# Rescheduling the distance, similarity and second-degree chain of the top-4 search phase across the ACT and DVE queues

A Trainium2 kernel in raw Bass, reviewed for correctness before it was run.

## The reference

~~~python
import numpy as np
import jax
import jax.numpy as jnp
def _softmax(x, axis=-1):
    return jax.nn.softmax(x, axis=axis)
def _gelu(x):
    return jax.nn.gelu(x, approximate=True)
def _silu(x):
    return jax.nn.silu(x)
def _sigmoid(x):
    return jax.nn.sigmoid(x)
def _layernorm(x, axis=-1, eps=1e-05):
    m = jnp.mean(x, axis=axis, keepdims=True)
    v = jnp.var(x, axis=axis, keepdims=True)
    return (x - m) / jnp.sqrt(v + eps)
def _scatter_add(tgt, idx, src, axis=0):
    return tgt.at[idx].add(src)
def _segment_sum(src, seg, n):
    return jax.ops.segment_sum(src, seg, n)
kernel_name = 'mk_adj_preln_d4_adj_r2_d4a346'
def setup_inputs(seed: int=0):
    np.random.seed(seed)
    _w = jnp.asarray
    def _rec_inputs():
        import jax
        import jax.numpy as jnp
        _gk = jax.random.key(seed)
        x = -0.000929 + 1 * jax.random.normal(jax.random.fold_in(_gk, 1), (4096, 128), jnp.float32)
        _a = jax.random.bernoulli(jax.random.fold_in(_gk, 2), 0.00390625, (4096, 4096))
        _a = jnp.logical_or(_a, jnp.eye(4096, dtype=bool))
        _af = _a.astype(jnp.float32)
        adj = _af
        return (x, adj)
    x, adj = _rec_inputs()
    def _L0_gnn_setup():
        import jax, jax.numpy as jnp
        import numpy as np
        N = 4096
        F_IN = 128
        F_OUT = 128
        BLOCK = 64
        def _graph_pool(out, adj):
            neg = jnp.asarray(jnp.finfo(out.dtype).min, out.dtype)
            def body(_, adj_blk):
                masked = jnp.where(adj_blk[:, :, None] != 0, out[None, :, :], neg)
                return (None, jnp.max(masked, axis=1))
            _, blocks = jax.lax.scan(body, None, adj.reshape(N // BLOCK, BLOCK, N))
            return blocks.reshape(N, out.shape[-1])
        key = jax.random.key(seed)
        k_in, k_adj, k_w, k_b = jax.random.split(key, 4)
        x = jax.random.normal(k_in, (N, F_IN), dtype=jnp.float32)
        adj = (jax.random.uniform(k_adj, (N, N)) < 0.01).astype(jnp.float32)
        adj = adj.at[jnp.arange(N), jnp.arange(N)].set(1.0)
        stdv = 1.0 / np.sqrt(F_OUT)
        weight = jax.random.uniform(k_w, (F_IN, F_OUT), minval=-stdv, maxval=stdv, dtype=jnp.float32)
        bias = jax.random.uniform(k_b, (F_OUT,), minval=-stdv, maxval=stdv, dtype=jnp.float32)
        return {'input': x, 'adj': adj, 'weight': weight, 'bias': bias}
    _L0_gnn_all = _L0_gnn_setup()
    _L0_gnn_in = {k: v for k, v in _L0_gnn_all.items() if k in ('weight', 'bias')}
    del _L0_gnn_all
    def _L1_gnn_setup():
        import jax, jax.numpy as jnp
        import numpy as np
        N = 8192
        F_IN = 128
        F_OUT = 128
        key = jax.random.key(seed)
        k1, k2, k3 = jax.random.split(key, 3)
        x = jax.random.normal(k1, (N, F_IN), dtype=jnp.float32)
        adj = jax.random.uniform(k2, (N, N), dtype=jnp.float32)
        stdv = 1.0 / np.sqrt(F_OUT)
        w = jax.random.uniform(k3, (2 * F_IN, F_OUT), dtype=jnp.float32, minval=-stdv, maxval=stdv)
        return {'input': x, 'adj': adj, 'weight': w}
    _L1_gnn_all = _L1_gnn_setup()
    _L1_gnn_in = {k: v for k, v in _L1_gnn_all.items() if k in ('weight',)}
    del _L1_gnn_all
    def _L2_gnn_setup():
        import jax, jax.numpy as jnp
        import numpy as np
        EPS = 1e-05
        MIN_NORM = 1e-15
        def _norm(x):
            return jnp.maximum(jnp.linalg.norm(x, axis=-1, keepdims=True), MIN_NORM)
        def _artanh(x):
            return jnp.arctanh(jnp.clip(x, -1.0 + EPS, 1.0 - EPS))
        def expmap0(u):
            un = _norm(u)
            return jnp.tanh(un) * u / un
        def logmap0(y):
            yn = _norm(y)
            return _artanh(yn) * y / yn
        def mobius_matvec(W, x):
            mx = x @ W
            xn = _norm(x)
            mxn = _norm(mx)
            res = jnp.tanh(mxn / xn * _artanh(xn)) * mx / mxn
            zero = jnp.all(mx == 0.0, axis=-1, keepdims=True)
            return jnp.where(zero, 0.0, res)
        def mobius_scalar_mul(r, x):
            xn = _norm(x)
            return jnp.tanh(r * _artanh(xn)) * x / xn
        def _clamp_abs(x, eps=1e-10):
            return jnp.where(x >= 0.0, jnp.maximum(x, eps), jnp.minimum(x, -eps))
        key = jax.random.key(seed)
        k1, k2, k3 = jax.random.split(key, 3)
        N, D_IN, D_OUT = (4096, 128, 128)
        AVG_DEG = 64.0
        v = 0.1 * jax.random.normal(k1, (N, D_IN), dtype=jnp.float32)
        X = expmap0(v)
        mask = (jax.random.uniform(k2, (N, N)) < AVG_DEG / N).astype(jnp.float32)
        mask = mask + jnp.eye(N, dtype=jnp.float32)
        A_hat = mask / mask.sum(-1, keepdims=True)
        W = jax.random.uniform(k3, (D_IN, D_OUT), dtype=jnp.float32)
        return {'X': X, 'A_hat': A_hat, 'W': W}
    _L2_gnn_all = _L2_gnn_setup()
    _L2_gnn_in = {k: v for k, v in _L2_gnn_all.items() if k in ('W',)}
    del _L2_gnn_all
    def _L3_gnn_setup():
        import jax, jax.numpy as jnp
        import numpy as np
        def _lap_mul(A, x):
            d = 1.0 / jnp.sqrt(jnp.sum(A, axis=-1))
            return d[:, None] * (A @ (d[:, None] * x))
        key = jax.random.key(seed)
        k1, k2, k3, k4, k5, k6 = jax.random.split(key, 6)
        N, D_IN, D_OUT = (2048, 128, 128)
        x = jax.random.normal(k1, (N, D_IN), dtype=jnp.float32)
        A = jax.random.uniform(k2, (N, N), dtype=jnp.float32)
        s1 = 1.0 / np.sqrt(D_IN)
        W1 = jax.random.uniform(k3, (D_IN, D_OUT), minval=-s1, maxval=s1, dtype=jnp.float32)
        b1 = jax.random.uniform(k4, (D_OUT,), minval=-s1, maxval=s1, dtype=jnp.float32)
        W2 = jax.random.uniform(k5, (D_IN, D_OUT), minval=-s1, maxval=s1, dtype=jnp.float32)
        b2 = jax.random.uniform(k6, (D_OUT,), minval=-s1, maxval=s1, dtype=jnp.float32)
        return {'x': x, 'A': A, 'W1': W1, 'b1': b1, 'W2': W2, 'b2': b2, 'sigma': 1, 'k': 4}
    _L3_gnn_all = _L3_gnn_setup()
    _L3_gnn_in = {k: v for k, v in _L3_gnn_all.items() if k in ('W1', 'b1', 'W2', 'b2')}
    del _L3_gnn_all
    return {'x': x, 'adj': adj, 'L0_gnn_weight': _L0_gnn_in['weight'], 'L0_gnn_bias': _L0_gnn_in['bias'], 'L1_gnn_weight': _L1_gnn_in['weight'], 'L2_gnn_W': _L2_gnn_in['W'], 'L3_gnn_W1': _L3_gnn_in['W1'], 'L3_gnn_b1': _L3_gnn_in['b1'], 'L3_gnn_W2': _L3_gnn_in['W2'], 'L3_gnn_b2': _L3_gnn_in['b2']}
def reference(x, adj, L0_gnn_weight, L0_gnn_bias, L1_gnn_weight, L2_gnn_W, L3_gnn_W1, L3_gnn_b1, L3_gnn_W2, L3_gnn_b2):
    import jax
    import jax.numpy as jnp
    def _L0_gnn_ref(input, adj, weight, bias):
        import jax, jax.numpy as jnp
        import numpy as np
        N = 4096
        F_IN = 128
        F_OUT = 128
        BLOCK = 64
        def _graph_pool(out, adj):
            neg = jnp.asarray(jnp.finfo(out.dtype).min, out.dtype)
            def body(_, adj_blk):
                masked = jnp.where(adj_blk[:, :, None] != 0, out[None, :, :], neg)
                return (None, jnp.max(masked, axis=1))
            _, blocks = jax.lax.scan(body, None, adj.reshape(N // BLOCK, BLOCK, N))
            return blocks.reshape(N, out.shape[-1])
        h = input @ weight
        out = jnp.maximum(adj @ h + bias, 0.0)
        return _graph_pool(out, adj)
    def _L1_gnn_ref(input, adj, weight):
        import jax, jax.numpy as jnp
        import numpy as np
        N = 8192
        F_IN = 128
        F_OUT = 128
        support = adj @ input
        h = jnp.concatenate([input, support], axis=1)
        return h @ weight
    def _L2_gnn_ref(X, A_hat, W):
        import jax, jax.numpy as jnp
        import numpy as np
        EPS = 1e-05
        MIN_NORM = 1e-15
        def _norm(x):
            return jnp.maximum(jnp.linalg.norm(x, axis=-1, keepdims=True), MIN_NORM)
        def _artanh(x):
            return jnp.arctanh(jnp.clip(x, -1.0 + EPS, 1.0 - EPS))
        def expmap0(u):
            un = _norm(u)
            return jnp.tanh(un) * u / un
        def logmap0(y):
            yn = _norm(y)
            return _artanh(yn) * y / yn
        def mobius_matvec(W, x):
            mx = x @ W
            xn = _norm(x)
            mxn = _norm(mx)
            res = jnp.tanh(mxn / xn * _artanh(xn)) * mx / mxn
            zero = jnp.all(mx == 0.0, axis=-1, keepdims=True)
            return jnp.where(zero, 0.0, res)
        def mobius_scalar_mul(r, x):
            xn = _norm(x)
            return jnp.tanh(r * _artanh(xn)) * x / xn
        def _clamp_abs(x, eps=1e-10):
            return jnp.where(x >= 0.0, jnp.maximum(x, eps), jnp.minimum(x, -eps))
        XW = mobius_matvec(W, X)
        sq = jnp.sum(XW * XW, axis=-1, keepdims=True)
        gamma = 2.0 / jnp.maximum(1.0 - sq, EPS)
        nominator = A_hat @ (gamma * XW)
        denominator = _clamp_abs(A_hat @ (gamma - 1.0))
        two_mean = nominator / denominator
        m = mobius_scalar_mul(0.5, two_mean)
        r = A_hat.sum(-1, keepdims=True)
        AXW = mobius_scalar_mul(r, m)
        return expmap0(jax.nn.relu(logmap0(AXW)))
    def _L3_gnn_ref(x, A, W1, b1, W2, b2, sigma, k):
        import jax, jax.numpy as jnp
        import numpy as np
        def _lap_mul(A, x):
            d = 1.0 / jnp.sqrt(jnp.sum(A, axis=-1))
            return d[:, None] * (A @ (d[:, None] * x))
        z = _lap_mul(A, x) @ W1 + b1
        z = jax.nn.leaky_relu(z, negative_slope=0.1)
        sq = jnp.sum(z * z, axis=-1)
        d2 = sq[:, None] + sq[None, :] - 2.0 * (z @ z.T)
        d2 = jnp.maximum(d2, 0.0)
        S = jnp.sqrt(d2 + 1e-10)
        S = jnp.exp(-S / (2.0 * sigma))
        order = jnp.argsort(-S, axis=-1)
        ranks = jnp.argsort(order, axis=-1)
        S = jnp.where(ranks < k, S, 0.0)
        A2 = S + A
        out = _lap_mul(A2, x) @ W2 + b2
        return out
    h = jnp.maximum(_layernorm(x, axis=-1), 0.0)
    x = x + _L0_gnn_ref(h, adj, L0_gnn_weight, L0_gnn_bias)
    h = jnp.maximum(_layernorm(x, axis=-1), 0.0)
    x = x + _L1_gnn_ref(h, adj, L1_gnn_weight)
    h = jnp.maximum(_layernorm(x, axis=-1), 0.0)
    x = x + _L2_gnn_ref(h, adj, L2_gnn_W)
    h = jnp.maximum(_layernorm(x, axis=-1), 0.0)
    x = x + _L3_gnn_ref(h, adj, L3_gnn_W1, L3_gnn_b1, L3_gnn_W2, L3_gnn_b2, 1, 4)
    return x
_drawn_inputs = setup_inputs
def setup_inputs(seed=0):
    import zlib
    import numpy as np
    out = dict(_drawn_inputs(seed))
    spreads = {}
    factors = {'L0_gnn_bias': 5.577,
     'L2_gnn_W': 8.0,
     'L3_gnn_W1': 8.0,
     'L3_gnn_b1': 8.0,
     'L3_gnn_b2': 8.0}
    for name, (base, spread) in spreads.items():
        noise = np.random.default_rng([zlib.crc32(name.encode()), seed]).standard_normal(out[name].shape)
        drawn = base * np.exp(spread * noise) if base else spread * noise
        out[name] = jnp.asarray(drawn.astype(out[name].dtype))
    for name, factor in factors.items():
        out[name] = (out[name] * factor).astype(out[name].dtype)
    return out
~~~

## The kernel before

This version passed the check below.

Parts that the change does not touch are left out, as marked.

~~~python
import numpy as np
import concourse.bass as bass
from concourse import mybir
from contextlib import ExitStack
F32, BF16, F8, I32, U32 = (mybir.dt.float32, mybir.dt.bfloat16, mybir.dt.float8e4, mybir.dt.int32,
                           mybir.dt.uint32)
ALU = mybir.AluOpType
ACT = mybir.ActivationFunctionType
AX = mybir.AxisListType.X
ts, ds = bass.ts, bass.ds
P = 128
G = 4
LN_EPS = 1e-5
BALL_EPS = 1e-5
MIN_NORM = 1e-15
MIN_DENOMINATOR = 1e-10
DISTANCE_EPS = 1e-10
SLOPE = 0.1
TOP = 4
LIST = 16
BASE = 8
MORE = (9, 10, 11, 12, 13, 14, 16)
FLT_MAX = float(np.finfo(np.float32).max)
BALL_CLIP = float(np.float32(1.0) - np.float32(BALL_EPS))
ARTANH_CLIP = float(0.5 * np.log((1.0 + BALL_CLIP) / (1.0 - BALL_CLIP)))
def program(nc, x, adj, w0, b0, w1, w2, w31, b31, w32, b32, out):
    N, F = x.shape
    NT = N // P
    NG = NT // G
    FE = F + 1
    FW = 3 * FE
    BPB = 512 // P
    ctx = ExitStack()
    with ctx:
        def sb(name, shape, dt):
            return ctx.enter_context(nc.sbuf_tensor(name, shape, dt))
        def sem(name):
            return ctx.enter_context(nc.semaphore(name))
        adjT_dram = nc.dram_tensor("adjT_panels", (NT, P, NT * P // 2), BF16).ap()
        feat_dram = nc.dram_tensor("pool_features", (N + 1, F), F32).ap()
        g2_dram = nc.dram_tensor("last_features", (N, F), F32).ap()
        X = sb("X", [P, NT, F], F32)
# ... lines 43 to 63 left out
        W = {k: sb(k, [P, F], F32) for k in ("W0", "W1a", "W1b", "W2", "W31", "W32")}
        B = {k: sb(k, [P, F], F32) for k in ("b0", "b31", "b32")}
# ... lines 66 to 82 left out
        IDX = sb("IDX", [P, NT, LIST], I32)
        idx_now = sb("idx_now", [P, 2, LIST], I32)
        DEG = sb("DEG", [P, NT], F32)
        FOUND = sb("FOUND", [P, NT], F32)
        missing = sb("missing", [P, NT], F32)
        missing_n = sb("missing_n", [P, 1], F32)
        LISTN = sb("LISTN", [P, NT], F32)
# ... lines 90 to 95 left out
        NOROW = sb("NOROW", [P, NT], F32)
        DSTD = sb("DSTD", [P, NT], F32)
        DINV = sb("DINV", [P, NT], F32)
# ... lines 99 to 103 left out
        SQ = sb("SQ", [P, NT], F32)
# ... lines 105 to 108 left out
        SQT = first[0:3, :, :, :].bitcast(BF16).rearrange("p a b i -> p (a b i)")
# ... lines 110 to 112 left out
        TI, S = (spare[:, at + k * 2 * NT * TOP:at + (k + 1) * 2 * NT * TOP].bitcast(dt)
# ... lines 114 to 121 left out
        bank = [ctx.enter_context(nc.psum_tensor(f"bank{i}", [P, 512], F32)) for i in range(8)]
# ... lines 123 to 222 left out
        SPLIT_OF_PREP = {0: 0, 1: 2, 2: 3, 3: 4}
        def part(u, g, k):
            return parts_of[u][:, ds(g * G, G), k * FE:(k + 1) * FE]
        def grp(t, g):
            return t[:, ds(g * G, G)]
        def turns(eng, body, first=0):
# ... lines 229 to 300 left out
        def _(pe):
            pe.wait_ge(s_const, 8)
            pe.wait_ge(s_loaded, 16 * 11)
            def aux(s, g):
                n, m = g + s * NG, g + SPLIT_OF_PREP[s] * NG
                pe.wait_ge(s_norm, n + 1)
                if s:
                    pe.wait_ge(s_side, 1 + (g if s == 1 else NG if s == 2 else g + NG))
                for q in range(G):
                    i = pe.transpose(psT[:, q * P:(q + 1) * P], hn[:, q, :], ident[:, :])
# ... lines 311 to 367 left out
            pe.matmul(psT[0:1, 1:1 + NT], longest[:, 0:1], ident[0:NT, 0:NT], start=True, stop=True)
            pe.matmul(psT[0:1, 1 + NT:1 + 2 * NT], longest[:, 1:2], upto[:, :], start=True, stop=True
                      ).then_inc(s_missing, 1)
            pparts = parts_of[1]
            def tri_chunk(g, q, c):
# ... lines 373 to 376 left out
                pe.matmul(bank[2 + c % 2][:, :], tri[:, :],
                          panel[:, q, c * BPB:(c + 1) * BPB, :].rearrange("p b i -> p (b i)"),
                          start=True, stop=True).then_inc(s_tri, 1)
            def firsts(g, q, last):
                t = g * G + q
                for c in range(NT // BPB):
# ... lines 383 to 393 left out
                    elif q + 1 < G:
                        tri_chunk(g, q + 1, c + 2 - NT // BPB)
                    elif not last:
                        tri_chunk(g + 1, 0, c + 2 - NT // BPB)
            def pool_turn(g, first_group, last):
                for q in range(G):
                    firsts(g, q, last)
                    if q == 2 and not first_group:
                        aux(1, g - 1)
            pe.wait_ge(s_parts, 2 * NG)
            tri_chunk(0, 0, 0)
            tri_chunk(0, 0, 1)
            pool_turn(0, True, False)
            with pe.Fori(1, NG - 1) as g:
                pool_turn(g, False, False)
            pool_turn(NG - 1, False, True)
            def blocks(u, q, j0, j1):
                for j in range(j0, j1):
# ... lines 412 to 433 left out
            def layer(u, ps, s):
                first_products(u, ps, lambda: aux(s - 1, NG - 1))
                with pe.Fori(1, NG) as g:
                    for q in range(G):
                        product(u, g, q, ps)
# ... lines 439 to 443 left out
            def z_aux(g, peeled):
# ... lines 445 to 454 left out
                i.then_inc(s_sqTp, 1)
            first_products(4, 3, lambda: aux(3, NG - 1))
            for q in range(G):
                product(4, 1, q, 3)
            z_aux(0, True)
            with pe.Fori(2, NG) as g:
                for q in range(G):
                    product(4, g, q, 3)
                z_aux(g - 1, False)
            pe.wait_ge(s_sum, 3 * NT + 4)
            def keys(g, first_tile=False):
                for q in range(G):
                    t = g * G + q
                    pe.wait_ge(s_zs, t + 1)
                    for c in range(8):
                        if first_tile and q == 0:
                            if c == 6:
                                z_aux(NG - 1, False)
                            pe.wait_ge(s_zT, c + 1 if c < 6 else NG)
                            pe.wait_ge(s_sqT, c + 1 if c < 6 else NG)
                        pe.wait_ge(s_keyrow, 8 * t + c + 1)
                        o = bank[c]
                        pe.matmul(o[:, :], zs[:, q % 2, :], zT[:, c * 512:(c + 1) * 512], start=True, stop=False)
                        pe.matmul(o[:, :], ones3[:, :], SQT[:, c * 512:(c + 1) * 512], start=False, stop=True
                                  ).then_inc(s_key, 1)
            keys(0, True)
            with pe.Fori(1, NG) as g:
                keys(g)
            pe.wait_ge(s_keyrow, 8 * NT + 8)
            first_products(5, 4, lambda: None)
            with pe.Fori(1, NG) as g:
                for q in range(G):
                    product(5, g, q, 4)
        @block.scalar
        def _(act):
# ... lines 490 to 499 left out
            def side_of(s, g):
                act.wait_ge(s_hw, g + s * NG + 1)
                act.copy(grp(side, g), psV[:, :].rearrange("p (q f) -> p q f", q=G)).then_inc(s_side, 1)
            def part0(u, g):
                act.wait_ge(s_gsc, g + u * NG + 2)
                act.copy(part(u, g, 0), gsc[:, :, :]).then_inc(s_p0, 1)
            def part1(u, g):
                act.wait_ge(s_rem, g + u * NG + 2)
                act.copy(part(u, g, 1), rem[:, :, :]).then_inc(s_p1, 1)
            def split(u, g):
                part0(u, g)
                part1(u, g)
            def turn(g, peeled):
                std_of(0, g)
# ... lines 514 to 517 left out
            split(0, NG - 1)
            def evac_panel(g, q, first_group):
                t = g * G + q
                if not first_group:
                    act.wait_ge(s_stored[q], 16 * g)
                    act.wait_ge(s_code, 8 * (t - G + 1))
                for c in range(4):
                    act.wait_ge(s_tr, 4 * t + c + 1)
                    act.sem_inc(waited["act"], 1)
                    act.activation(panel[:, q, c * 8:(c + 1) * 8, :].rearrange("p b i -> p (b i)"),
                                   bank[2 + c % 2][:, :].bitcast(BF16), ACT.Copy, saturate=False
                                   ).then_inc(s_panel, 1)
            def feat_store(g):
# ... lines 531 to 533 left out
            def turn(g, peeled):
                for q in range(G):
                    evac_panel(g, q, peeled)
                    if q == 1 and not peeled:
                        feat_store(g - 1)
                        part0(1, g - 1)
                    if q == 3 and not peeled:
                        part1(1, g - 1)
            turns(act, turn)
            feat_store(NG - 1)
# ... lines 544 to 546 left out
            def firsts(g, q, c0=0, c1=8):
                t = g * G + q
                for c in range(c0, c1):
                    act.wait_ge(s_tri, 8 * t + c + 1)
                    act.sem_inc(waited["act"], 1)
                    act.activation(first[:, q % 2, c * BPB:(c + 1) * BPB, :].rearrange("p b i -> p (b i)"),
                                   bank[2 + c % 2][:, :], ACT.Relu, saturate=False).then_inc(s_first, 1)
            def after(u, s, g, more=None):
                hT_of(s, g)
# ... lines 556 to 560 left out
            def turn(g, peeled):
                firsts(g, 0)
                if not (peeled or (isinstance(g, int) and g == 1)):
                    part1(2, g - 2)
                firsts(g, 1)
                firsts(g, 2, 0, 4)
# ... lines 567 to 573 left out
                if not peeled:
                    part0(2, g - 1)
            turn(0, True)
            turn(1, False)
            with act.Fori(2, NG) as g:
                turn(g, False)
            part1(2, NG - 2)
            std_of(1, NG - 1)
            after(2, 1, NG - 1)
# ... lines 583 to 592 left out
                act.activation(v[3][:, :], v[2][:, :], ACT.Ln).then_inc(s_ln, 1)
                act.wait_ge(s_targ, g + 1)
                act.activation(v[5][:, :], v[4][:, :], ACT.Tanh).then_inc(s_tanh, 1)
            def turn(g, peeled):
                if not peeled:
                    after(3, 2, g - 1, ball_in)
                std_of(2, g)
            turns(act, turn)
            after(3, 2, NG - 1, ball_in)
            def ball_out(g):
                act.wait_ge(s_ssm, NG + g + 1)
                act.activation(nn[:, :, :], ss[:, :, :], ACT.Sqrt).then_inc(s_nn, 1)
                act.wait_ge(s_ratio, NG + g + 1)
                act.activation(v[3][:, :], v[2][:, :], ACT.Ln).then_inc(s_ln, 1)
                act.wait_ge(s_targ, NG + g + 1)
                act.activation(v[5][:, :], v[4][:, :], ACT.Tanh).then_inc(s_tanh, 1)
            def turn(g, peeled):
                if not peeled:
                    after(4, 3, g - 1)
                ball_out(g)
                std_of(3, g)
            turns(act, turn)
            after(4, 3, NG - 1)
            def z_out(g):
                act.wait_ge(s_zTp, g + 1)
                act.copy(zT[:, ds(g * G * P, G * P)], psT[:, :]).then_inc(s_zT, 1)
                act.wait_ge(s_sqTp, g + 1)
                act.copy(SQT[:, ds(g * G * P, G * P)], psW[0:3, :].bitcast(BF16)[:, 0:G * P]).then_inc(s_sqT, 1)
            with act.Fori(0, NG - 1) as g:
                z_out(g)
            def similarities(g):
                act.wait_ge(s_d2, g + 1)
                act.activation(dist[:, :, :], d2c[:, :, :], ACT.Sqrt, bias=eps_dist[:, 0:1]).then_inc(s_sqrt, 1)
                act.wait_ge(s_sqrt, g + 1)
                act.activation(simil[:, :, :], dist[:, :, :], ACT.Exp, scale=-0.5).then_inc(s_exp, 1)
            def second_std(g):
                act.wait_ge(s_sdeg, g + 1)
                act.activation(sstd[:, :], sdeg[:, :], ACT.Sqrt).then_inc(s_sstd2, 1)
            def last_operand(g):
                act.wait_ge(s_gsc, g + 5 * NG + 2)
                act.dma_start(g2_dram[ds(g * G * P, G * P), :].rearrange("(t p) f -> p t f", p=P),
                              gsc[:, :, 0:F]).then_inc(s_g2, 16)
                part0(5, g)
            act.wait_ge(s_zT, NG - 1)
            act.copy(zs[:, 0, :], zT[:, 0:P]).then_inc(s_zs, 1)
            def turn(g, peeled, last=False):
                for q in range(G):
                    t = g * G + q
                    if not (last and q == G - 1):
                        if not (peeled and q == 0):
                            act.wait_ge(s_key, 8 * t)
                        act.copy(zs[:, (q + 1) % 2, :], zT[:, ts(t + 1, P)]).then_inc(s_zs, 1)
                    act.wait_ge(s_keyused, t + 1)
                    for c in range(8):
                        if peeled and q == 0 and c == 6:
                            z_out(NG - 1)
                        act.wait_ge(s_key, 8 * t + c + 1)
                        act.copy(rows[:, q % 2, c * 512:(c + 1) * 512], bank[c][:, :]).then_inc(s_keyrow, 1)
                    if not peeled:
                        (similarities, second_std, last_operand, lambda h: part1(5, h))[q](g - 1)
            turn(0, True)
            with act.Fori(1, NG - 1) as g:
                turn(g, False)
            turn(NG - 1, False, True)
            similarities(NG - 1)
            second_std(NG - 1)
            last_operand(NG - 1)
            part1(5, NG - 1)
            act.wait_ge(s_g2, 16 * NG)
            with act.Fori(0, NG // 2) as h:
                for r in range(2):
                    g = h * 2 + r
                    act.wait_ge(s_fin, g + 1)
                    act.dma_start(out[ds(g * G * P, G * P), :].rearrange("(t p) f -> p t f", p=P),
                                 fin[:, r, :, :]).then_inc(s_out[r], 16)
            for r in range(2):
                act.wait_ge(s_out[r], 16 * (NG // 2))
        @block.gpsimd
        def _(pool):
            pool.memset(zero_row[:, :], 0.0).then_inc(s_const, 1)
            pool.memset(ident[:, :], 0.0).then_inc(s_const, 1)
            pool.wait_ge(s_const, 2)
            pool.affine_select(out=ident[:, :], in_=ident[:, :], compare_op=ALU.not_equal, fill=1.0, base=0,
                               pattern=[[-1, P]], channel_multiplier=1).then_inc(s_const, 1)
            pool.iota(code_row[:, :], pattern=[[-1, P]], base=P, channel_multiplier=0,
                      allow_small_or_imprecise_dtypes=True)
            pool.iota(block_code[:, :, :], pattern=[[-P, NT], [0, 7]], base=N - P, channel_multiplier=0,
                      allow_small_or_imprecise_dtypes=True)
            pool.iota(parity[:, :], pattern=[[1, NT]], base=0, channel_multiplier=1)
            pool.memset(eps_ln[:, :], LN_EPS)
            pool.memset(eps_dist[:, :], DISTANCE_EPS)
            pool.memset(ones_col[:, :], 1.0)
            pool.memset(ones3[:, :], 1.0)
            pool.memset(gsc[:, :, F:FE], 1.0)
            pool.memset(wide[:, :, :], 0.0).then_inc(s_const, 1)
            pool.wait_ge(s_const, 4)
            pool.tensor_copy(identb[:, :], ident[:, :]).then_inc(s_const, 1)
            pool.tensor_tensor(diag_code[:, :], ident[:, :], code_row[:, :], ALU.mult).then_inc(s_const, 1)
            pool.affine_select(out=tri[:, :], in_=ident[:, :], compare_op=ALU.is_ge, fill=-1.0, base=0,
                               pattern=[[-1, P]], channel_multiplier=1).then_inc(s_const, 1)
            pool.sem_inc(s_rem, 1)
            pool.sem_inc(s_found1, 1)
            for k, (k0, k1) in enumerate(zip((BASE,) + MORE, MORE)):
                pool.memset(level[:, 0, k:k + 1], float(k0))
                pool.memset(level[:, 1, k:k + 1], float(k1 - k0))
            pool.memset(gath[:, :, BASE:LIST, :], 0.0).then_inc(s_const, 1)
            def remainder(u, g):
                pool.wait_ge(s_p0, g + u * NG + 1)
                pool.tensor_tensor(rem[:, :, :], gsc[:, :, :], part(u, g, 0), ALU.subtract).then_inc(s_rem, 1)
# ... lines 702 to 710 left out
            pool.affine_select(out=upto[:, :], in_=upto[:, :], compare_op=ALU.is_ge, fill=0.0, base=0,
                               pattern=[[1, NT]], channel_multiplier=-1).then_inc(s_upto, 1)
            with pool.Fori(0, NG) as g:
                split(0, g)
            def count_lists(g, q):
# ... lines 716 to 722 left out
            def turn(g, peeled):
                if not peeled:
                    pool.wait_ge(s_counted, 2 * g)
                for q in range(G):
                    count_lists(g, q)
                    if q == 0 and not peeled:
                        remainder(1, g - 1)
                    if q == 2 and not peeled:
                        part2(1, g - 1)
                pool.tensor_scalar(list_idx[:, :, :], listed[:, :, :], -1.0, float(N), ALU.mult, ALU.add
                                   ).then_inc(s_list_idx, 1)
                pool.wait_ge(s_list_idx, 2 * g + 1)
                pool.tensor_copy(grp(IDX, g), list_idx[:, :, :]).then_inc(s_list_idx, 1)
                pool.wait_ge(s_list_idx, 2 * g + 2)
            turns(pool, turn)
# ... lines 738 to 741 left out
            def gathers(g, q):
# ... lines 743 to 753 left out
                for k0, k1 in zip((BASE,) + MORE, MORE):
                    with pool.If(longest_list > k0):
                        for k in range(k0, k1):
                            pool.indirect_dma_start(gath[:, q % 2, k, :], None, feat_dram,
                                                    bass.IndirectOffsetOnAxis(idx_now[:, q % 2, k:k + 1], axis=0)
                                                    ).then_inc(s_gath[q % 2], 16)
            def turn(g, peeled):
                for q in range(G):
                    gathers(g, q)
            with pool.Fori(0, NG) as g:
                turn(g, False)
            pool.wait_ge(s_parts, 3 * NG)
            for u in (3, 4, 5):
                with pool.Fori(0, NG) as g:
                    split(u, g)
            pool.wait_ge(s_g2, 16 * NG)
            def last_gathers(g, q):
                t = NT + g * G + q
                pool.wait_ge(s_gath_used, t + 1)
                pool.tensor_copy(idx_now[:, q % 2, 0:TOP], TI[:, ds(g * G + q, 1), :].rearrange("p a k -> p (a k)")
                                 ).then_inc(s_idx, 1)
                pool.wait_ge(s_idx, t + 1)
                pool.sem_inc(waited["pool"], 1)
                for k in range(TOP):
                    pool.indirect_dma_start(gath[:, q % 2, k, :], None, g2_dram,
                                            bass.IndirectOffsetOnAxis(idx_now[:, q % 2, k:k + 1], axis=0)
                                            ).then_inc(s_gath2[q % 2], 16)
            with pool.Fori(0, NG) as g:
                for q in range(G):
                    last_gathers(g, q)
        @block.vector
        def _(dve):
            V = [t[:, :] for t in v]
# ... lines 787 to 793 left out
            dve.tensor_scalar(upto[:, :], parity[:, :], -16.0, 16.0, ALU.mult, ALU.add).then_inc(s_upto, 1)
            def per_row(t2, width=F):
                return t2.unsqueeze(2).to_broadcast([P, G, width])
            def bias3(k):
# ... lines 798 to 818 left out
            def operand(s, g):
# ... lines 820 to 823 left out
                if s == 3:
                    dve.tensor_tensor(gsc[:, :, 0:F], ps, per_row(grp(DINV, g)), ALU.mult).then_inc(s_gsc, 1)
                else:
                    dve.tensor_copy(gsc[:, :, 0:F], ps).then_inc(s_gsc, 1)
            def turn(g, peeled):
                if not peeled:
                    dve.wait_ge(s_norm, g)
                    dve.wait_ge(s_hTp, g)
                dve.tensor_copy(xg[:, :, :], grp(X, g)).then_inc(s_x, 1)
                normalise(0, g)
                if not peeled:
# ... lines 835 to 841 left out
            LSTEPS = 5
# ... lines 843 to 870 left out
            def layer0_out(g):
                dve.wait_ge(s_agg, (g + 1) * G + 2)
                dve.tensor_copy(grp(DEG, g), agg[:, :, F]).then_inc(s_y, 1)
                gsc_free(1, g)
                if isinstance(g, int) and g == 0:
                    pass
                else:
                    dve.wait_ge(s_feat, 16 * g)
                dve.tensor_tensor(tmp[:, :, :], agg[:, :, 0:F], bias3("b0"), ALU.add).then_inc(s_post, 1)
# ... lines 880 to 884 left out
            def turn(g, peeled):
# ... lines 886 to 891 left out
                dve.sem_inc(waited["dve"], 1)
                dve.tensor_reduce(grp(FOUND, g), found[:, :, :], axis=AX, op=ALU.add).then_inc(s_counted, 1)
                dve.tensor_reduce(grp(LISTN, g), found[:, :, NT:NT + LIST], axis=AX, op=ALU.add
                                  ).then_inc(s_counted, 1)
            turns(dve, turn)
# ... lines 897 to 919 left out
            with dve.If(short > 0):
                CH = N // 64
                feats = rows[:, :, :].rearrange("p a (j f) -> p (a j) f", f=F)
                with dve.Fori(0, NT) as t:
                    dve.memset(general_acc[:, :], 0.0).then_inc(s_gen, 1)
                    with dve.Fori(0, CH) as c:
# ... lines 926 to 964 left out
            def pool_floor(g):
                dve.wait_ge(s_gath_used, (g + 1) * G + 2)
                dve.tensor_tensor(agg[:, :, 0:F], tmp[:, :, :], grp(wide, g), ALU.max).then_inc(s_post, 1)
                dve.wait_ge(s_post, 2 * NG + g * 3 + 1)
            def pool_post(g):
                c = Count(2 * NG + g * 3 + 1)
                dve.tensor_tensor(agg[:, :, 0:F], agg[:, :, 0:F], per_row(grp(NOROW, g)), ALU.add).then_inc(s_post, 1)
                dve.wait_ge(s_post, c.up())
                dve.tensor_tensor(xg[:, :, :], grp(X, g), agg[:, :, 0:F], ALU.add).then_inc(s_x, 1)
                dve.tensor_tensor(grp(X, g), grp(X, g), agg[:, :, 0:F], ALU.add).then_inc(s_post, 1)
                dve.wait_ge(s_post, c.up())
                normalise(1, g)
# ... lines 977 to 979 left out
            def part2(g):
                dve.wait_ge(s_p1, g + 2 * NG + 1)
                dve.tensor_tensor(part(2, g, 2), rem[:, :, :], part(2, g, 1), ALU.subtract).then_inc(s_parts, 1)
            def turn(g, peeled, second=False):
                firsts_max(g, 0, 0)
                if not peeled:
# ... lines 986 to 1004 left out
                if not peeled:
                    remainder(g - 1)
            turn(0, True)
            turn(1, False, True)
            with dve.Fori(2, NG) as g:
                turn(g, False)
            pooled(NG - 1, G - 1)
            pool_floor(NG - 1)
# ... lines 1013 to 1022 left out
            ASTEPS = 17
# ... lines 1024 to 1052 left out
            ISTEPS = 26
            def operand_ball(g):
# ... lines 1055 to 1083 left out
                for _i in range(ISTEPS - c.k):
                    dve.sem_inc(s_hyp, 1)
                dve.tensor_tensor(gsc[:, :, 0:F], psW[:, :].rearrange("p (q f) -> p q f", q=G), per_row(V[9]),
                                  ALU.mult).then_inc(s_gsc, 1)
                dve.wait_ge(s_gsc, g + 3 * NG + 2)
            def turn(g, peeled):
# ... lines 1090 to 1095 left out
                dve.wait_ge(s_side, g + 2)
                dve.tensor_tensor(tmp[:, :, :], agg[:, :, 0:F], grp(side, g), ALU.add).then_inc(s_post, 1)
                dve.wait_ge(s_post, c.up())
                dve.tensor_tensor(xg[:, :, :], grp(X, g), tmp[:, :, :], ALU.add).then_inc(s_x, 1)
                dve.tensor_tensor(grp(X, g), grp(X, g), tmp[:, :, :], ALU.add).then_inc(s_post, 1)
                dve.wait_ge(s_post, c.up())
                normalise(2, g)
# ... lines 1103 to 1106 left out
            OSTEPS = 40
            def ball_out(g):
# ... lines 1109 to 1112 left out
                dve.wait_ge(s_hyp, c.up())
                dve.tensor_tensor(tmp[:, :, :], agg[:, :, 0:F], per_row(V[15]), ALU.mult).then_inc(s_hyp, 1)
                dve.wait_ge(s_hyp, c.up())
                for q in range(G):
# ... lines 1117 to 1128 left out
                dve.wait_ge(s_hyp, c.up())
                dve.tensor_tensor(V[6], V[6], grp(DEG, g), ALU.mult).then_inc(s_hyp, 1)
                dve.wait_ge(s_hyp, c.up())
                dve.tensor_scalar(V[6], V[6], 0.5, ARTANH_CLIP, ALU.mult, ALU.min).then_inc(s_hyp, 1)
# ... lines 1133 to 1147 left out
                dve.wait_ge(s_hyp, c.up())
                dve.tensor_tensor(tmp[:, :, :], tmp[:, :, :], per_row(V[8]), ALU.mult).then_inc(s_hyp, 1)
                dve.wait_ge(s_hyp, c.up())
                assert c.k <= OSTEPS, c.k
                for _i in range(OSTEPS - c.k):
                    dve.sem_inc(s_hyp, 1)
            def turn(g, peeled):
# ... lines 1155 to 1157 left out
                    operand(3, g - 1)
                dve.wait_ge(s_sum, (g + NG + 1) * G + 4)
                ball_out(g)
                c = Count(7 * NG + g)
                dve.tensor_tensor(xg[:, :, :], grp(X, g), tmp[:, :, :], ALU.add).then_inc(s_x, 1)
                dve.tensor_tensor(grp(X, g), grp(X, g), tmp[:, :, :], ALU.add).then_inc(s_post, 1)
                dve.wait_ge(s_post, c.up())
                normalise(3, g)
            turns(dve, turn)
            operand(3, NG - 1)
            def turn(g, peeled):
                for q in range(G):
                    take_product((g + 2 * NG) * G + q, q)
                dve.wait_ge(s_sum, (g + 2 * NG + 1) * G + 4)
                if not peeled:
                    dve.wait_ge(s_zTp, g)
                    dve.wait_ge(s_sqTp, g)
                c = Count(8 * NG + g * 12)
                dve.tensor_tensor(tmp[:, :, :], agg[:, :, 0:F], per_row(grp(DINV, g)), ALU.mult).then_inc(s_post, 1)
                dve.wait_ge(s_post, c.up())
                dve.tensor_tensor(tmp[:, :, :], tmp[:, :, :], bias3("b31"), ALU.add).then_inc(s_post, 1)
                dve.wait_ge(s_post, c.up())
                dve.scalar_tensor_tensor(xg[:, :, :], tmp[:, :, :], SLOPE, tmp[:, :, :], ALU.mult, ALU.max).then_inc(s_z, 1)
                dve.wait_ge(s_z, g + 1)
                for q in range(G):
                    dve.scalar_tensor_tensor(relu_junk[:, q, :], xg[:, q, :], 1.0, xg[:, q, :], ALU.mult,
                                             ALU.mult, accum_out=sqg[:, q:q + 1]).then_inc(s_post, 1)
                    dve.wait_ge(s_post, c.up())
                dve.tensor_copy(grp(SQ, g), sqg[:, :]).then_inc(s_post, 1)
                dve.wait_ge(s_post, c.up())
                dve.tensor_scalar(sqh[:, :], sqg[:, :], -0.5, None, ALU.mult).then_inc(s_post, 1)
                dve.wait_ge(s_post, c.up())
                dve.tensor_copy(sqp[:, :, 0], sqh[:, :]).then_inc(s_post, 1)
                dve.wait_ge(s_post, c.up())
                dve.tensor_tensor(sqr[:, :], sqh[:, :], sqp[:, :, 0], ALU.subtract).then_inc(s_post, 1)
                dve.wait_ge(s_post, c.up())
                dve.tensor_copy(sqp[:, :, 1], sqr[:, :]).then_inc(s_post, 1)
                dve.wait_ge(s_post, c.up())
                dve.tensor_tensor(sqp[:, :, 2], sqr[:, :], sqp[:, :, 1], ALU.subtract).then_inc(s_post, 1)
                dve.wait_ge(s_post, c.up())
                assert c.k == 12
                dve.sem_inc(s_sqp, 1)
            turns(dve, turn)
            def distances(g):
                dve.wait_ge(s_keyused, (g + 1) * G + 2)
                dve.scalar_tensor_tensor(d2[:, :, :], top_v[:, :, 0:TOP], -2.0, per_row(grp(SQ, g), TOP),
                                         ALU.mult, ALU.add).then_inc(s_topi, 1)
                dve.tensor_copy(grp(TI, g), top_i[:, :, 0:TOP]).then_inc(s_topi, 1)
                dve.wait_ge(s_topi, 2 * (g + 1))
                dve.tensor_scalar(d2c[:, :, :], d2[:, :, :], 0.0, None, ALU.max).then_inc(s_d2, 1)
            def second_degree(g):
                dve.wait_ge(s_exp, g + 1)
                dve.tensor_copy(grp(S, g), simil[:, :, :]).then_inc(s_w, 1)
                dve.tensor_reduce(ssum[:, :], simil[:, :, :], axis=AX, op=ALU.add).then_inc(s_w, 1)
                dve.wait_ge(s_w, 2 * (g + 1))
                dve.tensor_tensor(sdeg[:, :], ssum[:, :], grp(DEG, g), ALU.add).then_inc(s_sdeg, 1)
            def scaled_rows(g):
                dve.wait_ge(s_sstd2, g + 1)
                dve.reciprocal(sinv[:, :], sstd[:, :]).then_inc(s_sinv, 1)
                dve.wait_ge(s_sinv, 2 * g + 1)
                dve.tensor_copy(grp(D2INV, g), sinv[:, :]).then_inc(s_sinv, 1)
                dve.wait_ge(s_sinv, 2 * g + 2)
                gsc_free(5, g)
                if not (isinstance(g, int) and g == 0):
                    dve.wait_ge(s_g2, 16 * g)
                dve.tensor_tensor(gsc[:, :, 0:F], grp(side, g), per_row(sinv[:, :]), ALU.mult).then_inc(s_gsc, 1)
            def turn(g, first_group, second_group=False):
                for q in range(G):
                    t = g * G + q
                    dve.wait_ge(s_keyrow, 8 * (t + 1) + 8)
                    dve.sem_inc(waited["dve"], 1)
                    dve.max(top_v[:, q, :], rows[:, q % 2, :]).then_inc(s_top, 1)
                    dve.wait_ge(s_top, t + 1)
                    dve.sem_inc(waited["dve"], 1)
                    dve.max_index(top_i[:, q, :], top_v[:, q, :], rows[:, q % 2, :]).then_inc(s_keyused, 1)
                    if q == 0 and not first_group:
                        second_degree(g - 1)
                    if q == 1 and not first_group:
                        scaled_rows(0 if second_group else g - 1)
                distances(g)
            turn(0, True)
            turn(1, False, True)
            with dve.Fori(2, NG) as g:
                turn(g, False)
            second_degree(NG - 1)
            scaled_rows(NG - 1)
            def last(g, r, peeled):
                LS = 4 + 1 + G * (TOP - 1) + 1
                c = Count(g * 16)
                dve.tensor_copy(sg[:, :, :], grp(S, g)).then_inc(s_last, 1)
                dve.wait_ge(s_last, c.up())
                for q in range(G):
                    t = g * G + q
                    take_product((g + 3 * NG) * G + q, q)
                    dve.wait_ge(s_sum, (g + 3 * NG) * G + q + 5)
                    dve.wait_ge(s_gath2[q % 2], 16 * TOP * (g * 2 + q // 2 + 1))
                    for k in range(TOP - 1):
                        dve.scalar_tensor_tensor(agg[:, q, 0:F], gath[:, q % 2, k, :], sg[:, q, k:k + 1],
                                                 agg[:, q, 0:F], ALU.mult, ALU.add).then_inc(s_last, 1)
                        dve.wait_ge(s_last, c.up())
                    dve.scalar_tensor_tensor(agg[:, q, 0:F], gath[:, q % 2, TOP - 1, :], sg[:, q, TOP - 1:TOP],
                                             agg[:, q, 0:F], ALU.mult, ALU.add).then_inc(s_gath_used, 1)
                dve.wait_ge(s_gath_used, NT + (g + 1) * G + 2)
                dve.tensor_tensor(tmp[:, :, :], agg[:, :, 0:F], per_row(grp(D2INV, g)), ALU.mult).then_inc(s_last, 1)
                dve.wait_ge(s_last, c.up())
                dve.tensor_tensor(tmp[:, :, :], tmp[:, :, :], bias3("b32"), ALU.add).then_inc(s_last, 1)
                dve.wait_ge(s_last, c.up())
                if not peeled:
                    dve.wait_ge(s_out[r], 8 * (g - r))
                dve.tensor_tensor(fin[:, r, :, :], grp(X, g), tmp[:, :, :], ALU.add).then_inc(s_last, 1)
                dve.wait_ge(s_last, c.up())
                assert c.k == 16, c.k
                dve.sem_inc(s_fin, 1)
            last(0, 0, True)
            last(1, 1, True)
            with dve.Fori(1, NG // 2) as h:
                last(h * 2, 0, False)
                last(h * 2 + 1, 1, False)
_INS = ['x', 'adj', 'L0_gnn_weight', 'L0_gnn_bias', 'L1_gnn_weight', 'L2_gnn_W', 'L3_gnn_W1', 'L3_gnn_b1',
        'L3_gnn_W2', 'L3_gnn_b2']
def kernel(**inputs):
    import concourse.bacc as bacc
    from concourse.bass_utils import run_bass_kernel_spmd as run
    nc = bacc.Bacc("TRN2", target_bir_lowering=False, num_devices=1)
    arrays, args = {}, []
    for name in _INS:
        a = np.ascontiguousarray(inputs[name])
        arrays[f"in_{name}"] = a
        args.append(nc.dram_tensor(f"in_{name}", a.shape, mybir.dt.from_np(a.dtype), kind="ExternalInput").ap())
    out = nc.dram_tensor("out_x", inputs['x'].shape, F32, kind="ExternalOutput").ap()
    program(nc, *args, out)
    return run(nc, [arrays], core_ids=[0]).results[0]["out_x"]
~~~

## The change

The nearest-neighbour phase finds the four largest keys per row, turns them into similarities, and builds the scaled operand for the last graph product. The small per-group steps used to run on DVE in three places: at the end of the group's own turn, and after the first and the second `max_index` of the next group. The change spreads them over the next group's four row tiles. Each DVE step is issued behind a long `max` or `max_index`, each ACT step falls after a row copy, and `last_operand` and `part1(5, ...)` trail by two groups.

~~~diff
--- before.py
+++ after.py
@@ -634,9 +634,9 @@
                               gsc[:, :, 0:F]).then_inc(s_g2, 16)
                 part0(5, g)
             act.wait_ge(s_zT, NG - 1)
             act.copy(zs[:, 0, :], zT[:, 0:P]).then_inc(s_zs, 1)
-            def turn(g, peeled, last=False):
+            def turn(g, peeled, second_group=False, last=False):
                 for q in range(G):
                     t = g * G + q
                     if not (last and q == G - 1):
                         if not (peeled and q == 0):
@@ -648,13 +648,23 @@
                             z_out(NG - 1)
                         act.wait_ge(s_key, 8 * t + c + 1)
                         act.copy(rows[:, q % 2, c * 512:(c + 1) * 512], bank[c][:, :]).then_inc(s_keyrow, 1)
                     if not peeled:
-                        (similarities, second_std, last_operand, lambda h: part1(5, h))[q](g - 1)
+                        if q == 1:
+                            similarities(g - 1)
+                            if not second_group:
+                                last_operand(g - 2)
+                        if q == 2 and not second_group:
+                            part1(5, g - 2)
+                        if q == 3:
+                            second_std(g - 1)
             turn(0, True)
-            with act.Fori(1, NG - 1) as g:
+            turn(1, False, second_group=True)
+            with act.Fori(2, NG - 1) as g:
                 turn(g, False)
-            turn(NG - 1, False, True)
+            turn(NG - 1, False, last=True)
+            last_operand(NG - 2)
+            part1(5, NG - 2)
             similarities(NG - 1)
             second_std(NG - 1)
             last_operand(NG - 1)
             part1(5, NG - 1)
@@ -1199,49 +1209,65 @@
                 dve.sem_inc(s_sqp, 1)
             turns(dve, turn)
             def distances(g):
                 dve.wait_ge(s_keyused, (g + 1) * G + 2)
-                dve.scalar_tensor_tensor(d2[:, :, :], top_v[:, :, 0:TOP], -2.0, per_row(grp(SQ, g), TOP),
-                                         ALU.mult, ALU.add).then_inc(s_topi, 1)
                 dve.tensor_copy(grp(TI, g), top_i[:, :, 0:TOP]).then_inc(s_topi, 1)
                 dve.wait_ge(s_topi, 2 * (g + 1))
                 dve.tensor_scalar(d2c[:, :, :], d2[:, :, :], 0.0, None, ALU.max).then_inc(s_d2, 1)
-            def second_degree(g):
+            def take_similarities(g):
                 dve.wait_ge(s_exp, g + 1)
                 dve.tensor_copy(grp(S, g), simil[:, :, :]).then_inc(s_w, 1)
                 dve.tensor_reduce(ssum[:, :], simil[:, :, :], axis=AX, op=ALU.add).then_inc(s_w, 1)
+            def second_degree(g):
                 dve.wait_ge(s_w, 2 * (g + 1))
                 dve.tensor_tensor(sdeg[:, :], ssum[:, :], grp(DEG, g), ALU.add).then_inc(s_sdeg, 1)
-            def scaled_rows(g):
+            def second_inverse(g):
                 dve.wait_ge(s_sstd2, g + 1)
                 dve.reciprocal(sinv[:, :], sstd[:, :]).then_inc(s_sinv, 1)
+            def scaled_rows(g, first_group=False):
                 dve.wait_ge(s_sinv, 2 * g + 1)
                 dve.tensor_copy(grp(D2INV, g), sinv[:, :]).then_inc(s_sinv, 1)
-                dve.wait_ge(s_sinv, 2 * g + 2)
                 gsc_free(5, g)
-                if not (isinstance(g, int) and g == 0):
+                if not first_group:
                     dve.wait_ge(s_g2, 16 * g)
                 dve.tensor_tensor(gsc[:, :, 0:F], grp(side, g), per_row(sinv[:, :]), ALU.mult).then_inc(s_gsc, 1)
             def turn(g, first_group, second_group=False):
+                before = 0 if second_group else g - 1
                 for q in range(G):
                     t = g * G + q
                     dve.wait_ge(s_keyrow, 8 * (t + 1) + 8)
+                    if q == 0 and not first_group:
+                        dve.wait_ge(s_topi, 2 * before + 1)
                     dve.sem_inc(waited["dve"], 1)
                     dve.max(top_v[:, q, :], rows[:, q % 2, :]).then_inc(s_top, 1)
+                    if not first_group:
+                        if q == 0:
+                            distances(before)
+                        if q == 1:
+                            take_similarities(before)
+                        if q == 3:
+                            second_inverse(before)
                     dve.wait_ge(s_top, t + 1)
+                    if q == 3:
+                        dve.scalar_tensor_tensor(d2[:, :, :], top_v[:, :, 0:TOP], -2.0, per_row(grp(SQ, g), TOP),
+                                                 ALU.mult, ALU.add).then_inc(s_topi, 1)
                     dve.sem_inc(waited["dve"], 1)
                     dve.max_index(top_i[:, q, :], top_v[:, q, :], rows[:, q % 2, :]).then_inc(s_keyused, 1)
-                    if q == 0 and not first_group:
-                        second_degree(g - 1)
-                    if q == 1 and not first_group:
-                        scaled_rows(0 if second_group else g - 1)
-                distances(g)
+                    if not first_group:
+                        if q == 1:
+                            second_degree(before)
+                        if q == 3:
+                            scaled_rows(before, second_group)
             turn(0, True)
             turn(1, False, True)
             with dve.Fori(2, NG) as g:
                 turn(g, False)
+            distances(NG - 1)
+            take_similarities(NG - 1)
             second_degree(NG - 1)
+            second_inverse(NG - 1)
             scaled_rows(NG - 1)
+            dve.wait_ge(s_sinv, 2 * NG)
             def last(g, r, peeled):
                 LS = 4 + 1 + G * (TOP - 1) + 1
                 c = Count(g * 16)
                 dve.tensor_copy(sg[:, :, :], grp(S, g)).then_inc(s_last, 1)
~~~

## The check

The check is the build for the chip, then a run in the instruction-level simulator with its race detector on. The run must end, and the outputs must be finite and agree with the reference within bounds. The ways it can end:

A. it passes
B. a data race: two accesses to the same memory (SBUF, PSUM or DRAM) that nothing orders, a PSUM bank conflict among them
C. a semaphore race: a wait that different increments can meet, or an increment or clear that is not ordered with a wait and can change what the wait sees
D. deadlock or hang: instructions wait on each other for ever, whether the build finds the cycle, the simulator stops, or the run times out
E. NaN or inf turns up in an output or on the way
F. wrong values: finite, but they differ from the reference by more than the check allows
G. a read of memory that was never written or still holds another tile's data, or an access out of bounds
H. the build refuses the kernel: no space, an operand or instruction that the hardware rules do not allow, or a check of the builder such as low-precision accumulation
I. the chip stops the program with an error

## The review, before the run

Here NT = 32, G = 4, NG = 8. `s_keyused` and `s_keyrow` carry head starts of 2 and 8, as the unchanged waits imply.

**Deadlock, the first risk, since waits now sit between `max` and `max_index`.** Take turn g.
- DVE q0: `distances(g-1)` waits only on DVE's own increments and raises `s_d2` to g.
- ACT q1: copying tile 4g+1 needs `s_keyused >= 4g+2`, which is `max_index` of tile 4g-1. `similarities(g-1)` then finds `s_d2 = g`. `last_operand(g-2)` needs `scaled_rows(g-2)`, which DVE issued in turn g-1, q3.
- DVE q1: `take_similarities` waits for `s_exp >= g`, which ACT gives after copying the tile DVE already holds. `second_degree` follows `max_index(4g+1)`.
- ACT q3: copying tile 4g+3 needs `s_keyused >= 4g+4`, which is `max_index(4g+1)`. `second_std(g-1)` needs `s_sdeg = g`, sent right after it.
- DVE q3: `second_inverse` waits on that `second_std`. `scaled_rows(g-1)` needs `s_g2 >= 16(g-1)`, whose last DMA is `last_operand(g-2)` from ACT q1.

No cycle appears. In the tail, ACT runs `last_operand(6)` and `part1(5, 6)` before `similarities(7)`. Both depend on DVE turn 7 and on pool, not on `distances(7)`.

**Trip coverage on ACT.** Similarities and std run for 0..6 in turns 1..7, then 7. `last_operand` and `part1` run for 0..5 in turns 2..7, then 6 and 7. The final turn now passes `last=True` by keyword, so the third positional slot is not misread.

**`s_topi`.** The order is d2(0)=1, TI(0)=2, d2(1)=3, and so on. The wait `2 * before + 1` before the q0 `max` means d2 of the previous group is finished, so `top_v[:, 0]` may be overwritten. `distances` then waits for `2 * (g + 1)`. After the loop, 16 needs both remaining increments.

**`top_v`.** `d2` reads all four slots after `wait_ge(s_top, t + 1)` at q3, so all four maxima are in. The previous group's `max_index` on a slot is ordered by `s_keyused`, through ACT's row copy and `s_keyrow`.

**`top_i`.** TI is copied after `s_keyused >= 4(before+1)+2`, so all four indices are present. The `s_topi` wait finishes the copy before `max_index(4g)` overwrites slot 0.

**`d2`, `d2c`, `simil`.** d2(g) is written after `take_similarities(g-1)` saw `s_exp`, so the earlier `d2c` and `dist` are consumed. `simil` is rewritten only after the next `s_d2`, which follows DVE's `s_w` wait.

**`ssum`, `sdeg`, `sstd`.** Each rewrite lies behind the `s_sdeg` to `s_sstd2` round trip or the `s_sinv` wait.

**`sinv`, the place deserving least trust, because `wait_ge(s_sinv, 2 * g + 2)` was removed.**
- The wait 2g+1 counts g+1 reciprocals and g earlier D2INV copies, so it cannot be met early.
- The next reciprocal overwrites `sinv` only after `second_std` of its group. ACT issues that after `last_operand` waited on `s_gsc` for the product reading `sinv`.
- The D2INV copy precedes that product on the same queue. The passing code already allows a same-queue write after a read: `xg` reads X immediately before X is updated.
- `last` reads D2INV behind the new `dve.wait_ge(s_sinv, 2 * NG)`.

**`gsc`.** `gsc_free(5, g)` and `s_g2` still precede each write. Exactly g DMAs have been issued at that wait, so a shared count cannot be filled by a later one. Group 0 skips the DMA wait through `first_group`, as before.

**Other checks.**
- Loop offsets such as `(g-2)*G*P` start at 0 because the ACT loop starts at 2.
- S is waited through `s_w`. TI reaches pool through the complete `s_g2` chain.
- Arithmetic, dtypes and PSUM traffic are unchanged.
- Remaining doubt: undisclosed aliases among small tiles, the hidden body of `gsc_free`, and register pressure from added loop expressions.

Chances: A 87%, B 4%, C 2%, D 3%, E 0.5%, F 1.5%, G 0.5%, H 1%, I 0.5%.

Forecast: A

## The result

The version passed the check.

## An earlier try

An earlier version of this change failed with a data race:

~~~text
RaceCondition: Single-core race (core 0)
WRITE(partsA) without proper synchronization with prior op READ(partsA) which is DVE instruction #2909, but this WRITE is only synchronized with DVE instructions through #2907.
Prior Instruction I-10046 : DVE TensorScalarPtr out=[dt.float32@d2_set:[[16, 128], [1, 16]]] in=[dt.float32@partsA_set+1664:[[6192, 128], [8, 4], [1, 4]], -2, dt.float32@SQ_set:[[32, 128], [1, 4], [0, 4]]] op0=AluOpType.mult reverse0=False op1=AluOpType.add reverse1=False apply_transpose=False is_tensor_scalar_addr=False is_scalar_tensor_tensor=True is_tensor_tensor_scan=False negate_second_output=False  update:S[top_lists_ready]++1
Current Instruction I-10049 : DVE Max out=[dt.float32@partsA_set+1664:[[6192, 128], [1, 8]]] in=[dt.float32@rows_set:[[8192, 128], [1, 4096]]]  update:S[top_chain]++1
~~~

From that version to this one:

~~~diff
--- before.py
+++ after.py
@@ -1229,37 +1229,40 @@
                 gsc_free(5, g)
                 if not first_group:
                     dve.wait_ge(s_g2, 16 * g)
                 dve.tensor_tensor(gsc[:, :, 0:F], grp(side, g), per_row(sinv[:, :]), ALU.mult).then_inc(s_gsc, 1)
             def turn(g, first_group, second_group=False):
                 before = 0 if second_group else g - 1
                 for q in range(G):
                     t = g * G + q
                     dve.wait_ge(s_keyrow, 8 * (t + 1) + 8)
+                    if q == 0 and not first_group:
+                        dve.wait_ge(s_topi, 2 * before + 1)
                     dve.sem_inc(waited["dve"], 1)
                     dve.max(top_v[:, q, :], rows[:, q % 2, :]).then_inc(s_top, 1)
                     if not first_group:
                         if q == 0:
                             distances(before)
                         if q == 1:
                             take_similarities(before)
                         if q == 3:
                             second_inverse(before)
                     dve.wait_ge(s_top, t + 1)
+                    if q == 3:
+                        dve.scalar_tensor_tensor(d2[:, :, :], top_v[:, :, 0:TOP], -2.0, per_row(grp(SQ, g), TOP),
+                                                 ALU.mult, ALU.add).then_inc(s_topi, 1)
                     dve.sem_inc(waited["dve"], 1)
                     dve.max_index(top_i[:, q, :], top_v[:, q, :], rows[:, q % 2, :]).then_inc(s_keyused, 1)
                     if not first_group:
                         if q == 1:
                             second_degree(before)
                         if q == 3:
                             scaled_rows(before, second_group)
-                dve.scalar_tensor_tensor(d2[:, :, :], top_v[:, :, 0:TOP], -2.0, per_row(grp(SQ, g), TOP),
-                                         ALU.mult, ALU.add).then_inc(s_topi, 1)
             turn(0, True)
             turn(1, False, True)
             with dve.Fori(2, NG) as g:
                 turn(g, False)
             distances(NG - 1)
             take_similarities(NG - 1)
             second_degree(NG - 1)
             second_inverse(NG - 1)
             scaled_rows(NG - 1)
~~~

## Which parts matter

Each of these was run through the same check:

- the change without its part at lines 1228 to 1244 (from `dve.sem_inc(waited["dve"], 1)`) of the kernel before: deadlocked ("DeadlockException: Deadlock detected! / simulate(): machine quiescent with 10 timeline(s) still parked — deadlock: /   core 0 I-10049: parked on SemWait { wait: SyncWait { sync_type: semaphore, id: 185, ant_name: Some("top_lists_ready"), wait_mode: sem_ge_imm, wait_value: Some(2), wait_reg: None }, receive_overhead_ns: 7 }")

## Why

**`top_v` against the next group's `max`.** The earlier try decides this place. There `d2` was the last step of a turn, and nothing waited for it before the next turn's first `max`.

The report names a READ at `partsA_set+1664`, pattern `[8, 4], [1, 4]`, and a WRITE at the same offset, eight elements long. That is slot 0, so q = 0. It also shows that `top_v` lies inside `partsA`. The same DVE queue carried both instructions, and the detector still refused the pair.

The passing version adds `dve.wait_ge(s_topi, 2 * before + 1)` before that `max`. Per group `s_topi` gains one from `d2` and one from the `TI` copy. Before `d2(before)` it stands at 2·before, so the wait cannot be met early.

Moving `d2` ahead of `max_index` alone would not have ordered the pair, by the code. The row of tile 4g+4 needs `act.wait_ge(s_keyused, t + 1)`, that is 4g+5. With a head start of 2 this covers `max_index` only through tile 4g+2, and `d2(g)` comes after that in the queue. The wait alone would have ordered it; the move puts `max_index` between `d2` and the wait. Neither half alone was run.

**`s_topi` counts.** The run without the part at lines 1228 to 1244 decides this. It keeps the new `distances`, which no longer computes `d2`, with the old turn body. In code order `distances(0)` issues the `TI` copy, then `dve.wait_ge(s_topi, 2 * (g + 1))`. The only other increment, `d2`, is nowhere in the queue. The count stops at 1, and the tool shows a timeline parked on `top_lists_ready`, value 2. That name belongs to `s_topi`: the report of the earlier try shows `d2` updating it.

**ACT and DVE waiting on each other.** In DVE order, `scaled_rows(g-1)` follows `max(4g+3)`, which needs the row of tile 4g+3. In ACT order, the old place of `last_operand(g-1)`, at q2, comes before the copy of that row. ACT would have waited on `s_gsc` for DVE, and DVE on `s_keyrow` for ACT, for ever. Calling `last_operand(g - 2)` removes this: its product was issued in turn g-1. The slip was not run.

`second_inverse(g-1)` waits after `max(4g+3)`. ACT issues `second_std(g-1)` after copying that row, and its `s_sdeg` comes from DVE's q1. That closes no cycle.

**`sinv` after losing `wait_ge(s_sinv, 2 * g + 2)`.** The next reciprocal waits on `s_sstd2`. ACT reaches that `second_std` only after `last_operand` saw `s_gsc` from the product reading `sinv`, and the `D2INV` copy precedes the product. `last` reads `D2INV` behind `dve.wait_ge(s_sinv, 2 * NG)`, which is 16.

**`gsc` and its store.** When `scaled_rows(g)` waits for 16·g, exactly g stores have been issued, so the wait needs all of them in full.

**The final ACT turn.** `last=True` is passed by keyword. Left as a third positional argument, it would have set `second_group`, dropped `last_operand(5)` and asked for a slice past the last tile of `zT`. Not run.

**Not settled.** No run leaves out the ACT part alone, the `sinv` part alone, or either half of the fix. The body of `gsc_free` and the other aliases are in lines left out above; for them only the pass speaks.

## On a chip

No chip run is shown, and the pass says nothing of whether the new schedule is faster. The Trainium skill's page "VectorE: DVE Perf Modes" reports stale same-engine reads on silicon where no semaphore stands between writer and reader; in the moved chain each such read follows a wait in the code. Nothing shown tests that on a chip.

## The review in hindsight

The forecast was right. The deciding step was the `s_topi` paragraph: it wrote out the order of increments and read `2 * before + 1` as the line that frees `top_v[:, 0]`. The earlier try, which lacked that line and had `d2` last in the turn, raced at the same place.

The deadlock paragraph was sound too. It placed `similarities`, `last_operand` and `second_std` against the row copies DVE needs, and found `last_operand(g-2)` depending on the previous turn.

One supporting remark was too broad: "The passing code already allows a same-queue write after a read: `xg` reads X immediately before X is updated." The earlier try is a same-queue write after a read, and it was refused. The `X` pair does pass, but nothing shown says why it is accepted. The remark was not needed: the chain through `s_gsc`, `last_operand` and `second_std` already orders both readers of `sinv` before the next reciprocal.

## What to carry to other kernels

When a step, or the wait behind it, moves in a software pipeline, find the next writer of every buffer the step reads and the wait that covers that read. Sharing an engine queue did not count as ordering for `d2` and `max` here. When increments move between helpers, recount the semaphore per group: the helper without its moved partner parked for ever on a value of 2.
